# A change to a kernel

A Trainium2 kernel in raw Bass. Each change is traced through the code before it is run; then its result is given, and at the end why.

## The inputs

From the reference program:

~~~python
kernel_name = 'mk_xattn_seq_d4_seqx_r4_c736e4'
~~~

The reference program's inputs, by name, type and shape:

~~~text
x: float32 [8, 512, 256]
ctx_1024: float32 [8, 512, 256]
mask_SxS_fc0: float32 [512, 512]
L0_xattn_ln1_g: float32 [256]
L0_xattn_ln1_b: float32 [256]
L0_xattn_attn_qkv_w: float32 [768, 256]
L0_xattn_attn_qkv_b: float32 [768]
L0_xattn_attn_proj_w: float32 [256, 256]
L0_xattn_attn_proj_b: float32 [256]
L0_xattn_ln2_g: float32 [256]
L0_xattn_ln2_b: float32 [256]
L0_xattn_q_w: float32 [256, 256]
L0_xattn_q_b: float32 [256]
L0_xattn_k_w: float32 [256, 256]
L0_xattn_k_b: float32 [256]
L0_xattn_v_w: float32 [256, 256]
L0_xattn_v_b: float32 [256]
L0_xattn_ca_proj_w: float32 [256, 256]
L0_xattn_ca_proj_b: float32 [256]
L0_xattn_ln3_g: float32 [256]
L0_xattn_ln3_b: float32 [256]
L0_xattn_fc_w: float32 [1024, 256]
L0_xattn_fc_b: float32 [1024]
L0_xattn_proj_w: float32 [256, 1024]
L0_xattn_proj_b: float32 [256]
L1_xattn_Wq: float32 [256, 256]
L1_xattn_bq: float32 [256]
L1_xattn_Wk: float32 [256, 256]
L1_xattn_bk: float32 [256]
L1_xattn_Wv: float32 [256, 256]
L1_xattn_bv: float32 [256]
L1_xattn_Wo: float32 [256, 256]
L1_xattn_bo: float32 [256]
L1_xattn_ln_gamma: float32 [256]
L1_xattn_ln_beta: float32 [256]
L2_xattn_attn_ln_w: float32 [256]
L2_xattn_attn_ln_b: float32 [256]
L2_xattn_q_w: float32 [256, 256]
L2_xattn_q_b: float32 [256]
L2_xattn_k_w: float32 [256, 256]
L2_xattn_v_w: float32 [256, 256]
L2_xattn_v_b: float32 [256]
L2_xattn_o_w: float32 [256, 256]
L2_xattn_o_b: float32 [256]
L2_xattn_cross_ln_w: float32 [256]
L2_xattn_cross_ln_b: float32 [256]
L2_xattn_cq_w: float32 [256, 256]
L2_xattn_cq_b: float32 [256]
L2_xattn_ck_w: float32 [256, 256]
L2_xattn_cv_w: float32 [256, 256]
L2_xattn_cv_b: float32 [256]
L2_xattn_co_w: float32 [256, 256]
L2_xattn_co_b: float32 [256]
L2_xattn_mlp_ln_w: float32 [256]
L2_xattn_mlp_ln_b: float32 [256]
L2_xattn_fc1_w: float32 [1024, 256]
L2_xattn_fc1_b: float32 [1024]
L2_xattn_fc2_w: float32 [256, 1024]
L2_xattn_fc2_b: float32 [256]
L3_xattn_ln_g: float32 [256]
L3_xattn_ln_b: float32 [256]
L3_xattn_wq: float32 [256, 1024]
L3_xattn_bq: float32 [1024]
L3_xattn_wkv: float32 [256, 2048]
L3_xattn_bkv: float32 [2048]
L3_xattn_wo: float32 [1024, 256]
L3_xattn_bo: float32 [256]
~~~

## The kernel

This version passes the check below. Parts that the changes do not touch are left out, as marked.

~~~python
from contextlib import ExitStack
import numpy as np
import concourse.bass as bass
from concourse import mybir
F32 = mybir.dt.float32
F32R = mybir.dt.float32r
BF16 = mybir.dt.bfloat16
ALU = mybir.AluOpType
ACT = mybir.ActivationFunctionType
AX = mybir.AxisListType
P = 128
NB = 8
S = 512
E = 256
NT = S // P
NC = E // P
H = 16
HD = E // H
HS = 64
F = 4 * E
NF = F // P
EPS = 1e-5
NEG = -1e30
SELF0, CROSS0, MLP0, CROSS1, SELF2, CROSS2, MLP2, SELF3 = range(8)
ATTN = {SELF0: (False, True, False), CROSS0: (True, False, False), CROSS1: (True, False, False),
        SELF2: (False, False, True), CROSS2: (True, False, False)}
ATTN_NO = {s: n for n, s in enumerate(ATTN)}
CROSS_NO = {CROSS0: 0, CROSS1: 1, CROSS2: 2}
MLP_NO = {MLP0: 0, MLP2: 1}
UNITS = 2 * NB
G = 4
ROWS = 3 * HD + 2
R3 = H // 4
UNITS3 = R3 * NB
STEPS3 = 8
C_G, C_B = 0, 16
C_Q, C_K = 32, 42
C_Q3, C_K3 = 52, 60
C_V, C_F = 68, 76
N_COLS = 92
R_V, R_O = 0, 5
N_ROWS = 13
C_ID, C_MQ, C_MK = 0, P, 2 * P
BASE = 1
WCOLS = 4096
def program(nc, x_in, ctx_in, ctx_rows_in, masks_in, shapes_in, cols_in, rows_in, wts, out):
    es = ExitStack()
    with es:
        def sb(name, shape, dt=F32):
            return es.enter_context(nc.sbuf_tensor(name, shape, dt))
        def pb(name):
            return es.enter_context(nc.psum_tensor(name, [P, 512], F32))
        def sem(name):
            return es.enter_context(nc.semaphore(name))
        X = sb("X", [P, NB * NT, E])
        W = [sb("W_even", [P, WCOLS]), sb("W_odd", [P, WCOLS])]
        hot = nc.sbuf_base
        stk = sb("stk", [P, 32, S], F32R)
        hi = sb("hi", [P, 2, S], F32R)
        lo = sb("lo", [P, 2, S], F32R)
        misc = sb("misc", [P, 8, 512])
        V = sb("V", [P, 2, NT * H * 32])
        Pr = sb("Pr", [P, 2, G, S])
        sums = sb("sums", [P, 2, S])
# ... lines 65 to 70 stand in the diff
        ident = sb("ident", [P, P])
        identr = sb("identr", [P, P], F32R)
        shpb = sb("shpb", [P, 3 * P], BF16)
        shph = sb("shph", [P, 2, 3 * P], BF16)
        st6 = sb("st6", [P, NT, 6])
        mv = sb("mv", [P, NT, 2])
        rstd = sb("rstd", [P, 2, NT])
        mhalf = sb("mhalf", [P, NT])
        mx = sb("mx", [P, 2, 2, NT, G])
        mhl = sb("mhl", [P, 2, 2, NT, 2 * G], F32R)
        qabs = sb("qabs", [P, 4])
        qst = sb("qst", [P, 16])
        ctxT = misc[:, 0:4, :].rearrange("p (a c) n -> p a c n", a=2)
        ovs = misc[:, 4:6, :]
        raw = misc[:, 6:8, :]
        def last_stage(name, shape, at):
            return nc.alloc_sbuf_tensor_at(name, shape, F32, offset=hot + 4 * at)
        PT = last_stage("PT", [P, 2, 2, NT, S], 0)
        QK = last_stage("QK", [P, 2, 2, 2, S], 8192)
        AT_odd = last_stage("AT_odd", [P, 8, S], 12288)
        hcT_odd = last_stage("hcT_odd", [P, 2, NC, S], 16384)
        qk3_raw = last_stage("qk3_raw", [P, WCOLS], 0)
        Vh = V[:, :, :].rearrange("p a (t h c) -> p a t h c", t=NT, h=H)
        Vf = V[:, :, :].rearrange("p a n -> p (a n)")
        v3_n = 2 * NT * E
        V3 = Vf[:, 0:v3_n].rearrange("p (a t n) -> p a t n", a=2, t=NT)
        cT_even = Vf[:, v3_n:v3_n + NC * S].rearrange("p (c n) -> p c n", c=NC)
        hT3, cT3 = [hT, hcT_odd[:, 0]], [cT_even, hcT_odd[:, 1]]
        AT3 = [misc, AT_odd]
        later3 = sums[:, 0, :]
        mxf = mx[:, :, :, :, :].rearrange("p a b t g -> p (a b t g)")
        low3, total3, inv3 = (mxf[:, 2 * NT * n:2 * NT * (n + 1)].rearrange("p (t h) -> p t h", h=2) for n in range(3))
        h1T = V[:, :, :].rearrange("p a (b n) -> p (a b) n", n=S)
        ones = XH[:, 0, 0:P]
        shp = XH[:, 0:2, :].rearrange("p a n -> p (a n)")[:, 0:3 * P]
        half_shapes = sums[:, :, 0:3 * P]
        mask_q = W[0][:, 2048:4096].rearrange("p (t n) -> p t n", t=NT)
        mask_k = W[1][:, 2048:4096].rearrange("p (t n) -> p t n", t=NT)
        mask_hi, mask_lo = stk[:, 16:20, :], stk[:, 20:24, :]
        columns3 = Pr[:, 0, 0:2, :].rearrange("p a (k m) -> p (a k) m", m=P)
        MX = [pb("MX0"), pb("MX1")]
        ST = [pb("ST0"), pb("ST1")]
        OV = [pb("OV0"), pb("OV1")]
        LA = pb("LA")
        LB = pb("LB")
        LBt = LB[:, :].rearrange("p (t n) -> p t n", t=2)
        LAt = LA[:, :].rearrange("p (t n) -> p t n", t=2)
        FR = [MX[0], MX[1], ST[0], ST[1]]
        MAXB = [MX[0], MX[1], OV[1]]
        OUT = OV[0]
        S3, TP3 = [MX, ST], OV
        OUT3, JOB3 = LA, LB
        JOB3t = LBt
        def P3(qt, h):
            return Pr[:, qt // 2, 2 * (qt % 2) + h, :]
        x_loaded, consts_in = sem("x_loaded"), sem("consts_in")
        w_in = [sem(f"w_in{s}") for s in range(8)]
        w3_late = sem("w3_late")
        masks_loaded = sem("masks_loaded")
        ctx_rows_loaded = sem("ctx_rows_loaded")
        ctx_in_sem = [sem("ctx_even"), sem("ctx_odd")]
        brow_in = [sem("brow_even"), sem("brow_odd")]
        half_in, half_done = sem("half_in"), sem("half_done")
        shapes_done, pool_ready = sem("shapes_done"), sem("pool_ready")
        quant = sem("quant")
        quant_pe = sem("quant_pe")
        ln_stats, ln_mv, ln_pool, xh_ready = sem("ln_stats"), sem("ln_mv"), sem("ln_pool"), sem("xh_ready")
        la_full, la_free = sem("la_full"), sem("la_free")
        hi_done, wq_scaled = sem("hi_done"), sem("wq_scaled")
        stack_in = [[sem(f"stack_in{g}_{kind}") for kind in "kq"] for g in range(2)]
        mx_full, mx_red = sem("mx_full"), sem("mx_red")
        max_hi, max_split = sem("max_hi"), sem("max_split")
        mt_full, mt_evac = sem("mt_full"), sem("mt_evac")
        mrow_in = [sem("mrow_in0"), sem("mrow_in1")]
        st_full, st_masked, ex_done = sem("st_full"), sem("st_masked"), sem("ex_done")
        mask_split = sem("mask_split")
# ... lines 147 to 152 stand in the diff
            sem("fc_full"), sem("gelu_done"), sem("pr_full"), sem("pr_evac"), sem("ml_full"), sem("ml_evac"))
        bias3, later3_set, cols3_in, k3_apart = sem("bias3"), sem("later3_set"), sem("cols3_in"), sem("k3_apart")
        job3_full, job3_free = sem("job3_full"), sem("job3_free")
        sc3_full, low3_done, ex3_done, inv3_done = sem("sc3_full"), sem("low3_done"), sem("ex3_done"), sem("inv3_done")
        nm3_done, tp3_full = sem("nm3_done"), sem("tp3_full")
        tp3_evac = [sem("tp3_evac0"), sem("tp3_evac1")]
        pv3_done, at3_done, xb3_done = sem("pv3_done"), sem("at3_done"), sem("xb3_done")
        stored = sem("stored")
        pool_init, ones_set = sem("pool_init"), sem("ones_set")
        def wait(eng, s, v):
            if not isinstance(v, int) or v > 0:
                eng.wait_ge(s, v)
        QUANT_STEPS = 18
        JOINED = (CROSS0, SELF2, CROSS2)
        SCALED = {s: n + 1 for n, s in enumerate([*ATTN, SELF3])}
        def waits(eng, *pairs, apart=False):
            pairs = [(s, v if isinstance(v, int) else eng.to_reg(v)) for s, v in pairs]
            if apart and any(not isinstance(v, int) for _, v in pairs):
                eng.wait_ge(pool_ready, 1)
            for s, v in pairs:
                wait(eng, s, v)
        MASKED_BY_PE = (1, 2, 3)
        def brow_count(s):
            return 16 * sum(2 if x in ATTN_NO else 1 for x in range(s % 2, s + 1, 2))
        def addmask_of(s):
            return ATTN[s][2]
        def xt(b, t, n=1):
            return X[:, bass.ds(NT * b + t, n), :]
        def wq(s, m):
            return W[s % 2][:, 512 * m:512 * m + 512].rearrange("p (c o) -> p c o", c=NC)
        def stages(u):
            return dict(a=u < UNITS - 2, m=-1 <= u < UNITS - 1, b=0 <= u < UNITS, tail=u >= 1, op=u >= 2)
        def run_slots(eng, s, slot):
            for u in range(0 if s in JOINED else -2, 2):
                on = stages(u)
                if s in JOINED and u == 0:
                    on.update(tail=True, op=True)
                slot(u, u % 4, u // 2, (u // 2 + 1) // 2, on)
            with eng.Fori(0, 3) as k:
                for n in range(4):
                    slot(4 * k + (2 + n), (2 + n) % 4, 2 * k + (1 + n // 2), k + 1, stages(2 + n))
            for u in range(UNITS - 2, UNITS if s + 1 in JOINED else UNITS + 1):
                on = stages(u)
                if s + 1 in JOINED:
                    on.update(a=True, m=True)
                slot(u, u % 4, u // 2, (u // 2 + 1) // 2, on)
        def a_of(s, u, b):
            return (s + 1, b + 1 - NB) if isinstance(u, int) and u >= UNITS - 2 else (s, b + 1)
        def m_of(s, u):
            return s + 1 if isinstance(u, int) and u == UNITS - 1 else s
        def end_of(s, u, b):
            return (s - 1, NB - 1) if isinstance(u, int) and u == 0 else (s, b - 1)
# ... lines 205 to 224 left out
        class Unit3:
            def __init__(self, bs, r, k=0):
# ... lines 227 to 231 left out
                self.tail = R3 * bs + r >= 1
# ... lines 233 to 240 left out
        def run_slots3(eng, slot):
            slot(Unit3(-1, R3 - 1))
            for r in range(R3):
                slot(Unit3(0, r))
            with eng.Fori(0, (NB - 2) // 2) as k:
                for bs in (1, 2):
                    for r in range(R3):
                        slot(Unit3(bs, r, k))
            for bs, rs in ((NB - 1, range(R3)), (NB, (0,))):
                for r in rs:
                    slot(Unit3(bs, r))
        def norm3(b, which):
            return NB * SELF3 + 2 * b + which
        block = es.enter_context(nc.Block())
        @block.sync
        def _(sp):
            def load_weights(s):
                n = WCOLS if s in MLP_NO else WCOLS // 2
                sp.dma_start(W[s % 2][:, 0:n], wts[s]).then_inc(w_in[s], 16)
                if s in ATTN_NO:
                    r = R_V + ATTN_NO[s]
                    sp.dma_start(brow[:, s % 2, 0, :], rows_in[r:r + 1, :].broadcast_to([P, E])).then_inc(brow_in[s % 2], 16)
                load_output_bias(s)
            def load_output_bias(s):
                r = R_O + s
                sp.dma_start(brow[:, s % 2, 1, :], rows_in[r:r + 1, :].broadcast_to([P, E])).then_inc(brow_in[s % 2], 16)
            sp.dma_start(X[:, 0:NT, :], x_in[:, 0:NT, :]).then_inc(x_loaded, 16)
            sp.dma_start(cols[:, :], cols_in).then_inc(consts_in, 16)
            sp.dma_start(shp, shapes_in).then_inc(consts_in, 16)
            for h in range(2):
                sp.dma_start(cols3[HS * h:HS * h + HS, :], cols_in[h:P:2, C_Q3:C_Q3 + 16]).then_inc(cols3_in, 16)
            sp.dma_start(ident[:, :], shapes_in[:, C_ID:C_ID + P]).then_inc(consts_in, 16)
            for lo_p in (0, 64):
                for part in range(2):
                    sp.dma_start(half_shapes[lo_p:lo_p + 64, part, :],
                                 shapes_in[64 * part:64 * part + 64, :]).then_inc(half_in, 16)
            load_weights(0)
            sp.dma_start(X[:, NT:NB * NT, :], x_in[:, NT:NB * NT, :]).then_inc(x_loaded, 16)
            def load_ctx(b, par):
                sp.dma_start(ctxT[:, par, :, :], ctx_in[:, bass.ds(NC * b, NC), :]).then_inc(ctx_in_sem[par], 16)
            def attention(s):
                cross, causal, addmask = ATTN[s]
                n = ATTN_NO[s]
                def slot(u, c, b, p, on):
                    half, U, GB = c % 2, UNITS * n + u, NB * n + b
                    if isinstance(u, int) and u == 1:
                        load_next(s)
                    loads_ctx = not isinstance(u, int) or 2 <= u < UNITS - 2
                    if cross and half == 0 and loads_ctx:
                        sp.wait_ge(la_full, JOBS * (GB - 1) + J_K[1] + 1)
                        load_ctx(b + 1, 1 - c // 2)
                    if on["stack1"]:
# ... lines 293 to 300 stand in the diff
                        stack(U + 2, half, 0, GB + 1)
                    if on["b"]:
                        move(U, half, 0, GB)
                def stack(U, half, g, GBj):
                    free = (st_full, 32 * (U - 2) + 16 * (g + 1))
                    for kind, parts in ((0, (hi, lo, hi)), (1, (hi, hi, lo))):
                        parts_in = (la_free, JOBS * GBj + (J_K, J_Q)[kind][half] + 1)
                        waits(sp, *([free, parts_in] if kind == 0 else [parts_in]))
                        at = (8 if kind == 0 else 0) + G * g
                        for r, part in enumerate(parts):
                            lo_p = 64 * half + HD * r
                            sp.dma_start(stk[lo_p:lo_p + HD, at:at + G, :].bitcast(F32),
                                         part[64 * g:64 * g + 64, kind, :].bitcast(F32)).then_inc(stack_in[g][kind], 16)
                def max_rows(U, half, g):
                    sp.wait_ge(mt_evac, 2 * U + g + 1)
                    lo_p = 64 * half + 3 * HD
                    sp.dma_start(stk[lo_p:lo_p + 2, G * g:G * g + G, :].bitcast(F32),
                                 mrows[32 * g:32 * g + 2 * G, :]).then_inc(mrow_in[g], 16)
                def move(U, half, g, GBu):
                    waits(sp, (ov_evac, 2 * U + g + 1),
# ... lines 321 to 327 stand in the diff
                def with_stack1(u, c, b, p, on):
                    slot(u, c, b, p, dict(on, stack1=on["m"]))
                run_slots(sp, s, with_stack1)
            def layer3(s):
                for part in (2, 3):
                    sp.dma_start(W[0][:, 2048 * (part - 2):2048 * (part - 1)],
                                 wts[s][:, 2048 * part:2048 * part + 2048]).then_inc(w3_late, 16)
                def load_ctx_rows(b):
                    sp.dma_start(XH[:, :, :], ctx_rows_in[:, bass.ds(NT * b, NT), :]).then_inc(ctx_rows_loaded, 16)
                def slot(u):
                    if u.r == 0 and u.norm_next:
                        turned = JOB_NO[-1, R3 - 1, ("tx", 1)] if u.bs == 0 else JOB_NO[u.bs - 1, 2, ("tx", 1)] + 64 * u.k
                        sp.wait_ge(job3_full, turned + 1)
                        load_ctx_rows(u.b + 1)
                    if u.r == R3 - 1 and u.out:
                        sp.wait_ge(job3_free, job3(u, "o") + 1)
                        sp.dma_start(out[:, bass.ds(NT * (u.b - 1), NT), :], xt(u.b - 1, 0, NT)).then_inc(stored, 16)
                    if u.bs == NB:
                        for t in range(NT):
                            sp.wait_ge(job3_free, JOB_NO[NB, t, ("o", 0)] + 1)
                            sp.dma_start(out[:, NT * (NB - 1) + t:NT * (NB - 1) + t + 1, :], xt(NB - 1, t)).then_inc(stored, 16)
                load_ctx_rows(0)
                run_slots3(sp, slot)
                sp.wait_ge(stored, 16 * (NB - 1 + NT))
            def load_next(s):
                wait(sp, x_done, NB * s)
                if s + 1 < SELF3:
                    load_weights(s + 1)
                elif s + 1 == SELF3:
                    sp.dma_start(qk3_raw[:, :], wts[SELF3][:, 0:WCOLS]).then_inc(w_in[SELF3], 16)
                    load_output_bias(SELF3)
                if s == CROSS1:
                    sp.dma_start(mask_q, masks_in[:, 0:NT, :]).then_inc(masks_loaded, 16)
                    sp.dma_start(mask_k, masks_in[:, NT:2 * NT, :]).then_inc(masks_loaded, 16)
                if s + 1 in JOINED and s + 1 in CROSS_NO:
                    load_ctx(0, 0)
                    load_ctx(1, 1)
            sp.wait_ge(pool_ready, 1)
            for s in range(8):
                if s not in JOINED:
                    wait(sp, x_done, NB * s)
                if s not in ATTN:
                    load_next(s)
                if s in ATTN:
                    attention(s)
                elif s == SELF3:
                    layer3(s)
        @block.tensor
        def _(pe):
            def mm(o, l, r, start=True, stop=True):
                return nc.tensor.matmul(o, l, r, start=start, stop=stop)
# ... lines 379 to 386 left out
            def attention(s):
                n = ATTN_NO[s]
                def slot(u, c, b, p, on):
# ... lines 390 to 400 left out
                    for i in range(8):
                        g = i // 4
                        if on["m"] and i % 4 == 0:
                            for kind in range(2):
                                pe.wait_ge(stack_in[g][kind], 48 * (U + 2))
                        if on["b"] and i % 4 == 0:
                            pe.wait_ge(mrow_in[g], 16 * (U + 1))
                        for j in range(4):
# ... lines 409 to 417 left out
                            if at == (0, 1) and on["tail"]:
# ... lines 419 to 458 left out
                def max_tile(causal, U, half, i, qt):
# ... lines 460 to 462 left out
                    lo_p, k_n = 64 * half, P * (qt + 1) if causal else S
                    q = stk[lo_p:lo_p + 3 * HD, i, P * qt:P * qt + P]
                    last = mm(bank[:, 0:k_n], q, stk[lo_p:lo_p + 3 * HD, 8 + i, 0:k_n], True, not causal)
# ... lines 466 to 468 left out
                def score_tile(U, half, i, h):
                    _, causal, addmask = ATTN[s]
                    at, head, kt = 32 * U + 4 * i + h, G * (i // 4) + h, i % 4
# ... lines 472 to 474 left out
                    last = mm(ST[h % 2][:, q0:S], k, stk[lo_p:lo_p + ROWS, head, q0:S], True,
# ... lines 476 to 482 left out
                def add_later(o, lo_p, at):
                    rows = slice(lo_p, lo_p + 64)
                    for part in range(2):
                        last = mm(o, shph[rows, part, C_ID:C_ID + P], shph[rows, part, at:at + P], False, part == 1)
                    return last
                def values(causal, U, half, vpar, i):
# ... lines 489 to 493 left out
                    for h in range(G):
                        last = mm(OUT[32 * h:32 * h + 32, q0:S], Vh[:, vpar, kt, 8 * half + G * g + h, :], Pr[:, i % 2, h, q0:S],
                                  kt == 0, kt == NT - 1)
                    last.then_inc(pv_done, 1)
                def turn_max(U, half, g, ops):
                    pe.wait_ge(max_split, 2 * U + g + 1)
                    wait(pe, mt_evac, 2 * U + g)
                    wait(pe, op_evac, BASE + ops)
                    for t in range(NT):
                        last = nc.tensor.transpose(LB[0:2 * G, P * t:P * t + P], mhl[:, half, g, t, :].bitcast(F32), ident[:, :])
                    last.then_inc(mt_full, 1)
                def project_out(so, GBo, j, t, turned):
                    if t == 0:
                        pe.wait_ge(at_ready, BASE + 2 * (GBo + 1))
                        wait(pe, mt_evac, turned)
                        wait(pe, op_evac, BASE + 2 * GBo + j)
# ... lines 510 to 547 left out
            def layer3(s):
# ... lines 549 to 560 left out
                def slot(u):
# ... lines 562 to 565 left out
                    for t in range(STEPS3):
# ... lines 567 to 577 left out
                        if t < 2 and u.tail:
# ... lines 579 to 581 left out
                        if t == 2 and u.tail:
# ... lines 583 to 588 left out
                def scores(u, t):
                    pair, qt, T = t // NT, t % NT, u.step(t)
                    k_n, tok = P * (qt + 1), slice(P * qt, P * qt + P)
                    for h in range(2):
                        if not u.static or T >= 2:
                            pe.wait_ge(ex3_done, 2 * T - 3 + h)
                        rows = slice(HS * h, HS * h + HS)
                        q, k = (QK[rows, u.r % 2, pair, kind, :] for kind in (1, 0))
# ... lines 597 to 606 left out
                def values(u, pair):
# ... lines 608 to 611 left out
                    for kt in range(NT):
                        for h in range(2):
                            at = HS * (2 * pair + h)
                            last = mm(OUT3[HS * h:HS * h + HS, P * kt:S], V3[:, u.r % 2, kt, at:at + HS],
                                      PT[:, pair, h, kt, P * kt:S], kt == 0, kt == NT - 1)
# ... lines 617 to 619 left out
                def project(u, n):
                    free_bank(job3(u, "kq", n))
                    kind, bl = n % 2, 2 * ((u.r + 1) % R3) + n // 2
                    even = (u.bs + (u.r + 1) // R3) % 2
                    w, source = ((w_k, cT3[even]), (w_q, hT3[even]))[kind]
# ... lines 625 to 640 left out
                def project_out(u, part):
                    if part == 0:
                        pe.wait_ge(at3_done, 8 * u.b)
                        free_bank(job3(u, "o"))
                    last = out_tile((u.bs - 1) % 2, u.r, (4 * part, 4 * part + 4))
                    if part == 1:
# ... lines 647 to 683 left out
        def _(act):
# ... lines 685 to 687 left out
            def attention(s):
                cross, causal, addmask = ATTN[s]
                n = ATTN_NO[s]
                def slot(u, c, b, p, on):
                    half, U, GB1 = c % 2, UNITS * n + u, NB * n + b + 1
                    sa, _ = a_of(s, u, b)
                    for i in range(8):
                        for h in range(G):
# ... lines 696 to 698 left out
                            if at == (0, 2) and on["tail"]:
# ... lines 700 to 712 left out
                def high_part(sa, U, GBj, half, kind):
                    act.wait_ge(la_full, JOBS * GBj + (J_K, J_Q)[kind][half] + 1)
                    for g in range(2):
                        wait(act, stack_in[g][kind], 48 * (U + 2))
                    at = (C_K, C_Q)[kind] + 2 * ATTN_NO[sa] + half
                    nc.scalar.activation(hi[:, kind, :], LA[:, :], ACT.Identity, bias=cols[:, at:at + 1]).then_inc(hi_done, 1)
                def product_out(U, g):
                    act.wait_ge(pv_done, 8 * U + 4 * (g + 1))
                    wait(act, ov_moved[g], 32 * U)
                    nc.scalar.activation(ovs[:, g, :], OUT[:, :], ACT.Copy).then_inc(ov_evac, 1)
                def exp_tile(u, U, i, h):
# ... lines 724 to 730 left out
                    nc.scalar.activation(Pr[:, i % 2, h, q0:S], ST[h % 2][:, q0:S], ACT.Exp).then_inc(ex_done, 1)
                def rows_out(U, g):
                    act.wait_ge(mt_full, 2 * U + g + 1)
                    wait(act, mrow_in[g], 16 * U)
                    nc.scalar.activation(mrows[32 * g:32 * g + 2 * G, :], LB[0:2 * G, :], ACT.Copy).then_inc(mt_evac, 1)
# ... lines 736 to 755 left out
            def layer3(s):
                def slot(u):
# ... lines 758 to 761 left out
                    for t in range(STEPS3):
# ... lines 763 to 768 left out
                        if t < 2 and u.tail:
# ... lines 770 to 772 left out
                        if t == 2 and u.tail:
# ... lines 774 to 785 left out
                def projected(u, n):
                    act.wait_ge(job3_full, job3(u, "kq", n) + 1)
                    kind, bl = n % 2, 2 * ((u.r + 1) % R3) + n // 2
                    at = (8, 0)[kind] + bl
                    nc.scalar.activation(QK[:, (u.r + 1) % 2, n // 2, kind, :], JOB3[:, :], ACT.Identity,
# ... lines 791 to 809 left out
            act.wait_ge(pool_ready, 1)
            for s in range(8):
                if s not in JOINED:
                    wait(act, x_done, NB * s)
                if s in ATTN:
                    attention(s)
                elif s in MLP_NO:
                    mlp(s)
                else:
                    layer3(s)
        @block.vector
        def _(dve):
            def statistics(N, rows, t):
                if t == 0:
                    wait(dve, ln_mv, NT * N)
                nc.vector.bn_stats(st6[:, t, :], rows).then_inc(ln_stats, 1)
            def combine(N):
                waits(dve, (xh_ready, N), apart=True)
                for t in range(NT):
                    waits(dve, (ln_stats, NT * N + t + 1), apart=True)
                    nc.vector.bn_aggr(mv[:, t, :], st6[:, t, :]).then_inc(ln_mv, 1)
            def layer_norm(N, tile):
                for t in range(NT):
                    statistics(N, tile(t), t)
                combine(N)
            def layer_norm_x(N, b):
                layer_norm(N, lambda t: xt(b, t))
            def add_to_x(b, j, bank, done):
                nc.vector.tensor_tensor(xt(b, 2 * j, 2), bank, xt(b, 2 * j, 2), ALU.add).then_inc(done, 1)
            def attention(s):
                cross, causal, addmask = ATTN[s]
                n = ATTN_NO[s]
                def slot(u, c, b, p, on):
                    half, par = c % 2, c // 2
                    U, GB = UNITS * n + u, NB * n + b
                    sa, ba = a_of(s, u, b)
                    se, be = end_of(s, u, b)
                    if isinstance(u, int) and u == UNITS - 2 and on["a"]:
                        prepare(s + 1)
                    for i in range(8):
                        if on["m"] and i % 4 == 0:
                            wait(dve, max_split, 2 * (U + 1) - 3 + i // 4)
                        for j in range(4):
                            if on["m"]:
                                max_tile(m_of(s, u), U + 1, 1 - half, i, j)
                            if on["b"] and addmask and j not in MASKED_BY_PE:
                                add_mask(u, U, i, j)
                            at = (i, j)
                            if i == 0 and half == 0 and on["a"]:
                                if j == 0 and sa > 0:
                                    wait(dve, x_done, NB * (sa - 1) + ba + 1)
# ... lines 861 to 868 stand in the diff
                                dve.wait_ge(op_full, BASE + 2 * (GB - 1) + (1 if j == 0 else 2))
                                add_to_x(be, 0 if j == 0 else 1, LBt, op_evac)
                            if at in ((1, 1), (2, 1)) and half == 1 and on["a"]:
                                values_out(sa, GB + 1, 1 - par, i - 1)
                def max_tile(sm, U, half, i, qt):
                    _, causal, addmask = ATTN[sm]
                    at = 32 * U + 4 * i + qt
                    waits(dve, (mx_full, at + 1), apart=addmask)
                    bank, m = MAXB[(4 * i + qt) % 3], mx[:, half, i // 4, qt, i % 4:i % 4 + 1]
                    if addmask:
                        nc.vector.tensor_tensor_reduce(bank[:, :], bank[:, :], mask_q[:, qt, :], 1.0, -3.0e38,
                                                       ALU.add, ALU.max, m).then_inc(mx_red, 1)
                    else:
                        k_n = P * (qt + 1) if causal else S
                        nc.vector.tensor_reduce(m, bank[:, 0:k_n], AX.X, ALU.max).then_inc(mx_red, 1)
                def add_mask(u, U, i, h):
                    at = 32 * U + 4 * i + h
# ... lines 886 to 897 stand in the diff
                    nc.vector.scalar_tensor_tensor(lo[:, kind, :], LA[:, :], cols[:, at:at + 1], hi[:, kind, :].bitcast(F32),
                                                   ALU.add, ALU.subtract).then_inc(la_free, 1)
                def values_out(sa, GBj, vpar, j):
                    dve.wait_ge(la_full, JOBS * GBj + J_V + j + 1)
                    to = Vh[:, vpar, 2 * j:2 * j + 2, :, :].rearrange("p t h (d two) -> p t h d two", two=2)[:, :, :, :, 0]
                    bias = brow[:, sa % 2, 0:1, :].rearrange("p t (h d) -> p t h d", h=H).broadcast_to([P, 2, H, HD])
                    nc.vector.tensor_tensor(to, LAt[:, :, :].rearrange("p t (h d) -> p t h d", h=H), bias, ALU.add).then_inc(la_free, 1)
                run_slots(dve, s, slot)
            def mlp(s):
                m = MLP_NO[s]
                def batch(b, more):
                    if more:
                        layer_norm_x(NB * s + b + 1, b + 1)
                    for j in range(2):
                        dve.wait_ge(pr_full, 2 * (NB * m + b) + j + 1)
                        add_to_x(b, j, OV[j][:, :].rearrange("p (t n) -> p t n", t=2), pr_evac)
                layer_norm_x(NB * s, 0)
                batch(0, True)
                with dve.Fori(1, NB - 1) as b:
                    batch(b, True)
                batch(NB - 1, False)
            def scale_queries(s, w, scale):
                dve.wait_ge(w_in[s], 16)
                nc.vector.tensor_scalar(w, w, scale, None, ALU.mult).then_inc(wq_scaled, 1)
            def heads_apart(s):
                dve.wait_ge(w_in[s], 16)
                raw3 = qk3_raw[:, :].rearrange("p (x d two) -> p x two d", d=HS, two=2)
                apart = W[1][:, :].rearrange("p (x two d) -> p x two d", d=HS, two=2)
                half = WCOLS // (4 * HS)
                nc.vector.tensor_copy(apart[:, half:], raw3[:, half:]).then_inc(k3_apart, 1)
                nc.vector.tensor_scalar(apart[:, 0:half], raw3[:, 0:half], -HS ** -0.5, None, ALU.mult).then_inc(wq_scaled, 1)
            def quantize():
                w = W[CROSS1 % 2]
                up, down = Pr[:, 0, :, :], Pr[:, 1, :, :]
                gam, thr, neg = qst[:, 0:4], qst[:, 4:8], qst[:, 8:12]
                wm = w[:, 0:2048].rearrange("p (m n) -> p m n", m=4)
                dve.wait_ge(w_in[CROSS1], 16)
                nc.vector.tensor_reduce(qabs[:, :], wm, AX.X, ALU.add, apply_absolute_value=True).then_inc(quant, 4)
                dve.wait_ge(quant_pe, 1)
                nc.vector.tensor_scalar(gam, LA[:, 0:4], 1.0 / (E * E), None, ALU.mult).then_inc(quant, 1)
                dve.wait_ge(quant, 5)
                nc.vector.tensor_scalar(thr, gam, 1e-5, 0.5, ALU.add, ALU.mult).then_inc(quant, 1)
                dve.wait_ge(quant, 6)
                nc.vector.tensor_scalar(neg, thr, -1.0, None, ALU.mult).then_inc(quant, 1)
                dve.wait_ge(quant, 7)
                for k in range(4):
                    nc.vector.tensor_scalar(up[:, k, :], wm[:, k, :], thr[:, k:k + 1], gam[:, k:k + 1],
                                            ALU.is_gt, ALU.mult).then_inc(quant, 1)
                    nc.vector.tensor_scalar(down[:, k, :], wm[:, k, :], neg[:, k:k + 1], gam[:, k:k + 1],
                                            ALU.is_lt, ALU.mult).then_inc(quant, 1)
                dve.wait_ge(quant, 15)
                nc.vector.tensor_tensor(up, up, down, ALU.subtract).then_inc(quant, 1)
# ... lines 950 to 953 left out
            def layer3(s):
                def slot(u):
                    for t in range(STEPS3):
                        if t >= 1 and u.on:
                            invert(u, t - 1)
                        if t == 0 and u.tail:
                            invert(Unit3(*u.back()), STEPS3 - 1)
# ... lines 961 to 966 left out
                        if t < 2 and u.tail:
# ... lines 968 to 987 left out
                def smallest(u, t):
                    qt, T = t % NT, u.step(t)
                    k_n = P * (qt + 1)
                    for h in range(2):
                        waits(dve, (sc3_full, 2 * T + h + 1), apart=True)
                        bank = S3[h][t % 2][:, 0:k_n]
                        nc.vector.tensor_tensor_reduce(bank, bank, later3[:, S - k_n:S], 1.0, 3.0e38, ALU.add, ALU.min,
                                                       low3[:, qt, h:h + 1]).then_inc(low3_done, 1)
                def invert(u, t):
                    qt, T = t % NT, u.step(t)
                    dve.wait_ge(ex3_done, 2 * T + 2)
                    nc.vector.reciprocal(inv3[:, qt, :], total3[:, qt, :]).then_inc(inv3_done, 1)
# ... lines 1000 to 1022 left out
                nc.vector.tensor_copy(columns3, cols[:, C_V:C_V + 8].rearrange("p (k a) -> p k a", a=1).broadcast_to([P, 8, P])
                                      ).then_inc(bias3, 1)
                nc.vector.memset(later3[:, 0:S - P], 0.0).then_inc(later3_set, 1)
                nc.vector.tensor_scalar(later3[:, S - P:S], shpb[:, C_MQ:C_MQ + P], -1.0, None, ALU.mult).then_inc(later3_set, 1)
# ... lines 1027 to 1034 left out
            for n, done in enumerate((op_full, op_evac, at_ready)):
                nc.vector.memset(qst[:, n:n + 1], 0.0).then_inc(done, BASE)
# ... lines 1037 to 1042 left out
            def prepare(s):
# ... lines 1044 to 1047 left out
                scale_queries(s, W[s % 2][:, 0:512], HD ** -0.5)
# ... lines 1049 to 1056 left out
                if s in ATTN:
                    if s not in JOINED:
                        prepare(s)
                    attention(s)
                elif s in MLP_NO:
                    dve.wait_ge(brow_in[s % 2], brow_count(s))
                    mlp(s)
                else:
                    dve.wait_ge(brow_in[s % 2], brow_count(s))
                    heads_apart(s)
                    layer3(s)
        @block.gpsimd
        def _(pool):
            def layer_norm(N, rows, turned=None, turned_at=0):
                rows_scale(N)
                rows_centre(N, rows, turned, turned_at)
                rows_times(N)
            def rows_scale(N):
                waits(pool, (ln_mv, NT * (N + 1)),
                      (xh_ready, N), apart=True)
                nc.gpsimd.tensor_scalar(rstd[:, 0, :], mv[:, :, 1], EPS, None, ALU.add).then_inc(ln_pool, 1)
                pool.wait_ge(ln_pool, 3 * N + 1)
                nc.gpsimd.tensor_tensor(rstd[:, 1, :], rstd[:, 0, :], mhalf[:, :], ALU.pow).then_inc(ln_pool, 1)
            def rows_centre(N, rows, turned=None, turned_at=0):
                pool.wait_ge(ln_pool, 3 * N + 2)
                if turned is not None:
                    wait(pool, turned, turned_at)
                nc.gpsimd.tensor_tensor(XH[:, :, :], rows, mv[:, :, 0:1].broadcast_to([P, NT, E]),
                                        ALU.subtract).then_inc(ln_pool, 1)
            def rows_times(N):
                pool.wait_ge(ln_pool, 3 * N + 3)
                nc.gpsimd.tensor_tensor(XH[:, :, :], XH[:, :, :], rstd[:, 1, :].rearrange("p (t a) -> p t a", a=1).broadcast_to([P, NT, E]),
                                        ALU.mult).then_inc(xh_ready, 1)
            def add_bias(s, b):
                bias = brow[:, s % 2, 1:2, :].broadcast_to([P, NT, E])
                nc.gpsimd.tensor_tensor(xt(b, 0, NT), xt(b, 0, NT), bias, ALU.add).then_inc(x_done, 1)
            def split_max(half, g, hi_sem, lo_sem, at):
                nc.gpsimd.tensor_copy(mhl[:, half, g, :, 0:G], mx[:, half, g, :, :]).then_inc(hi_sem, 1)
                pool.wait_ge(hi_sem, at + 1)
                nc.gpsimd.tensor_tensor(mhl[:, half, g, :, G:2 * G], mx[:, half, g, :, :],
                                        mhl[:, half, g, :, 0:G].bitcast(F32), ALU.subtract).then_inc(lo_sem, 1)
            def attention(s):
                n = ATTN_NO[s]
                def slot(u, c, b, p, on):
                    half = c % 2
                    U, GB = UNITS * n + u, NB * n + b
                    if on["b"]:
                        maxima(U, half, 1)
                    if half == 0 and on["a"]:
                        sa, ba = a_of(s, u, b)
                        layer_norm(NB * sa + ba, xt(ba, 0, NT), la_full, JOBS * GB + 2)
# ... lines 1108 to 1114 stand in the diff
                        pool.wait_ge(op_evac, BASE + 2 * GB)
                        add_bias(*end_of(s, u, b))
                def maxima(U, half, g):
                    waits(pool, (mx_red, 32 * U + 16 * (g + 1)),
                          (mt_full, 2 * (U - 2) + g + 1), apart=True)
                    split_max(half, g, max_hi, max_split, 2 * U + g)
                run_slots(pool, s, slot)
            def mlp(s):
                m = MLP_NO[s]
                def batch(b, more):
                    if more:
                        layer_norm(NB * s + b + 1, xt(b + 1, 0, NT), ml_full, 2 * (NB * m + b + 1))
                    pool.wait_ge(pr_evac, 2 * (NB * m + b + 1))
                    add_bias(s, b)
                layer_norm(NB * s, xt(0, 0, NT))
                batch(0, True)
                with pool.Fori(1, NB - 1) as b:
                    batch(b, True)
                batch(NB - 1, False)
            def layer3(s):
                def slot(u):
                    for t in range(STEPS3):
                        if t >= 1 and u.on:
                            normalize(u, t - 1)
                        if t == 0 and u.tail:
                            normalize(Unit3(*u.back()), STEPS3 - 1)
                        if u.on and u.r == 0 and t == 2:
                            add_bias(u.b)
                        if u.turn and t < 3:
                            norm_part(u, t)
                def normalize(u, t):
                    qt, T = t % NT, u.step(t)
                    k_n = P * (qt + 1)
                    waits(pool, (inv3_done, T + 1), apart=True)
                    for h in range(2):
                        tile = P3(qt, h)[:, 0:k_n]
                        nc.gpsimd.tensor_scalar(tile, tile, inv3[:, qt, h:h + 1], None, ALU.mult).then_inc(nm3_done, 1)
                def norm_part(u, t):
                    N = norm3(u.b + 1, u.r - 1)
                    if t == 0:
                        rows_scale(N)
                    elif t == 1 and u.r == 1:
                        rows_centre(N, XH[:, :, :])
                    elif t == 1:
                        turned = JOB_NO[u.bs, 1, ("tc", 1)] + 64 * u.k
                        rows_centre(N, xt(u.b + 1, 0, NT), job3_full, turned + 1)
                    else:
                        rows_times(N)
                def add_bias(b):
                    bias = brow[:, s % 2, 1:2, :].broadcast_to([P, NT, E])
                    nc.gpsimd.tensor_tensor(xt(b, 0, NT), xt(b, 0, NT), bias, ALU.add).then_inc(xb3_done, 1)
# ... lines 1166 to 1181 left out
            nc.gpsimd.tensor_scalar(cols[:, C_Q:C_Q + 10], cols[:, C_Q:C_Q + 10], HD ** -0.5, None, ALU.mult).then_inc(pool_init, 1)
# ... lines 1183 to 1216 left out
def head_order():
    return np.arange(E).reshape(2, 2, G, HD).transpose(0, 1, 3, 2).reshape(-1)
def head_order3():
    return np.arange(H * HS).reshape(H // 2, 2, HS).transpose(0, 2, 1).reshape(-1)
def kernel(**inputs):
# ... lines 1222 to 1226 left out
    weights, cols, rows = [None] * 8, np.zeros((P, N_COLS), np.float32), np.zeros((N_ROWS, E), np.float32)
    def put(at, vector):
        cols[:, at:at + vector.size // P] = vector.reshape(-1, P).T
    for s, (g, o, qkv, wo, qkv_b, bo) in ATTN_NAMES.items():
# ... lines 1231 to 1240 left out
        rows[R_V + ATTN_NO[s]], rows[R_O + s] = v_b, a[bo]
        put(C_G + 2 * s, a[g])
        put(C_B + 2 * s, a[o])
    for s, (g, o, fw, fb, pw, pb_) in MLP_NAMES.items():
        weights[s] = np.concatenate([by_partition(a[fw].T), by_partition(a[pw].T)], axis=1)
        put(C_F + NF * MLP_NO[s], a[fb])
        rows[R_O + s] = a[pb_]
# ... lines 1248 to 1256 left out
    rows[R_O + SELF3] = a["L3_xattn_bo"]
# ... lines 1258 to 1260 left out
    arrays = {
        "x_t": a["x"].reshape(NB * NT, P, E).transpose(1, 0, 2),
        "ctx_t": a["ctx_1024"].transpose(2, 0, 1).reshape(NC, P, NB, S).transpose(1, 2, 0, 3).reshape(P, NB * NC, S),
        "ctx_rows": a["ctx_1024"].reshape(NB * NT, P, E).transpose(1, 0, 2),
        "masks": np.concatenate([m.reshape(NT, P, S).transpose(1, 0, 2) for m in (a["mask_SxS_fc0"], a["mask_SxS_fc0"].T)], axis=1),
        "shapes": np.concatenate([np.eye(P, dtype=np.float32), later, later.T], axis=1),
        "cols": cols,
        "rows": rows,
# ... lines 1269 to 1272 left out
    aps = {k: nc.dram_tensor("in_" + k, v.shape, F32, kind="ExternalInput").ap() for k, v in arrays.items()}
    out = nc.dram_tensor("out_x", (P, NB * NT, E), F32, kind="ExternalOutput").ap()
    program(nc, aps["x_t"], aps["ctx_t"], aps["ctx_rows"], aps["masks"], aps["shapes"], aps["cols"], aps["rows"],
            [aps[f"w{s}"] for s in range(8)], out)
    r = run_bass_kernel_spmd(nc, [{"in_" + k: v for k, v in arrays.items()}], core_ids=[0])
    return r.results[0]["out_x"].transpose(1, 0, 2).reshape(NB, S, E)
~~~

## The check

Each version is built for the chip and then run in the instruction-level simulator with its race detector on. The run must end, and the outputs must be finite and agree with the reference within bounds. A version can fail by a data race, a semaphore race, a deadlock, NaN or inf, wrong values, a read of memory that it has not written, or a refusal by the build. The simulator fills memory that was never written with NaN and refuses most reads of bytes that still belong to an earlier tile.

## Change 1, to the kernel above

~~~diff
--- before.py
+++ after.py
@@ -65,6 +65,8 @@
         XH = sb("XH", [P, NT, E])
         hT = sb("hT", [P, NC, S])
         mrows = sb("mrows", [P, S])
+        few = sb("few", [P, 2, 32])
+        spread = nc.dram_tensor("spread", (2, 2 * G, S), F32, kind="Internal").ap()
         cols = sb("cols", [P, N_COLS])
         cols3 = sb("cols3", [P, 16])
         brow = sb("brow", [P, 2, 2, E])
@@ -147,6 +149,7 @@
         pv_done, ov_evac = sem("pv_done"), sem("ov_evac")
         ov_moved = [sem("ov_moved0"), sem("ov_moved1")]
         recip_done, at_ready = sem("recip_done"), sem("at_ready")
+        spread_out, spread_in = sem("spread_out"), sem("spread_in")
         op_full, op_evac, x_done = sem("op_full"), sem("op_evac"), sem("x_done")
         v_ones = sem("v_ones")
         fc_full, gelu_done, pr_full, pr_evac, ml_full, ml_evac = (
@@ -293,8 +296,11 @@
                         stack(U + 1, 1 - half, 1, GB + half)
                     if on["tail"]:
                         move(U - 1, 1 - half, 1, GB - 1 + half)
+                        spread_rows(U - 1, 1 - half)
                     if on["b"]:
                         max_rows(U, half, 1)
+                    if on["tail"]:
+                        widen(U - 1, 1 - half)
                     if on["m"]:
                         max_rows(U + 1, 1 - half, 0)
                     if on["a"]:
@@ -321,7 +327,14 @@
                           (at_ready, BASE + U - 1),
                           (op_full, BASE + 2 * GBu))
                     sp.dma_start(raw[64 * g:64 * g + 64, half, :], ovs[0:P:2, g, :]).then_inc(ov_moved[g], 16)
-                    sp.dma_start(sums[64 * g:64 * g + 64, half, :], ovs[1:P:2, g, :]).then_inc(ov_moved[g], 16)
+                    sp.dma_start(few[64 * g:64 * g + 64, half, :], ovs[1:P:32, g, :].rearrange("h (c n) -> h c n", n=32)).then_inc(ov_moved[g], 16)
+                def spread_rows(U, half):
+                    sp.wait_ge(recip_done, U + 1)
+                    sp.dma_start(spread[half].rearrange("h (c n) -> (h c) n", n=32), few[:, half, :]).then_inc(spread_out, 16)
+                def widen(U, half):
+                    waits(sp, (spread_out, 16 * (U + 1)), (at_ready, BASE + U))
+                    rows = spread[half].rearrange("h (a n) -> h a n", a=1).broadcast_to([2 * G, HD, S])
+                    sp.dma_start(sums[:, half, :], rows).then_inc(spread_in, 16)
                 if cross and s not in JOINED:
                     load_ctx(0, 0)
                     load_ctx(1, 1)
@@ -861,8 +874,8 @@
                                 statistics(NB * sa + ba, xt(ba, j), j)
                             if at == (1, 0) and half == 0 and on["a"]:
                                 combine(NB * sa + ba)
-                            if at in ((3, 1), (3, 2), (4, 0), (4, 1)) and on["tail"]:
-                                invert(U, 1 - half, j - 1 if i == 3 else j + 2)
+                            if at == (1, 3) and on["tail"]:
+                                invert(U, 1 - half)
                             if at in (((5, 2), (6, 2)) if half == 0 else ((4, 0), (6, 0))) and on["a"]:
                                 low_part(sa, U, half, i - 5 if half == 0 else (i - 4) // 2)
                             if at in ((7, 0), (7, 3)) and half == 0 and on["op"]:
@@ -886,12 +899,10 @@
                     dve.wait_ge(st_full, at + 1)
                     nc.vector.tensor_tensor(ST[h % 2][:, :], ST[h % 2][:, :], mask_k[:, i % 4, :],
                                             ALU.add).then_inc(st_masked, 1)
-                def invert(U, half, j):
-                    if j == 0:
-                        dve.wait_ge(ov_moved[0], 32 * U)
-                        dve.wait_ge(ov_moved[1], 32 * U)
-                    part = sums[:, half, P * j:P * j + P]
-                    nc.vector.reciprocal(part, part).then_inc(recip_done, 1)
+                def invert(U, half):
+                    for g in range(2):
+                        dve.wait_ge(ov_moved[g], 32 * U)
+                    nc.vector.reciprocal(few[:, half, :], few[:, half, :]).then_inc(recip_done, 1)
                 def low_part(sa, U, half, kind):
                     dve.wait_ge(hi_done, 2 * (U + 2) + kind + 1)
                     at = (C_K, C_Q)[kind] + 2 * ATTN_NO[sa] + half
@@ -1108,7 +1119,7 @@
                     if on["m"]:
                         maxima(U + 1, 1 - half, 0)
                     if on["tail"]:
-                        pool.wait_ge(recip_done, 4 * U)
+                        pool.wait_ge(spread_in, 16 * U)
                         nc.gpsimd.tensor_tensor(raw[:, 1 - half, :], raw[:, 1 - half, :], sums[:, 1 - half, :],
                                                 ALU.mult).then_inc(at_ready, 1)
                     if half == 0 and on["op"]:
~~~

### Trace

1. Hunks in order.
 - `few` [P,2,32] fp32 in SBUF and `spread` (2,8,512) in DRAM are new.
 - Semaphores `spread_out` and `spread_in` are new.
 - SP slot: `spread_rows(U - 1, 1 - half)` after the tail `move`, and `widen(U - 1, 1 - half)` between the two `max_rows`.
 - `move`: the second DMA now fills `few` from 4 partitions instead of `sums` from 64.
 - DVE: one `invert` at (1,3) replaces four at (3,1)..(4,1), so `recip_done` rises by 1 per unit, not 4.
 - Pool: the multiply waits `spread_in, 16 * U` instead of `recip_done, 4 * U`.

2. Space. Bytes per partition: X 32768, W 32768, stk 65536, hi and lo 8192, misc, V and Pr 49152, sums, XH and hT 12288, mrows 2048, cols 368, cols3 64, brow 4096, ident and identr 1024, shpb 768, shph 1536, small tiles 1024. The total is 211632, and `few` adds 256 to reach 211888. The Trainium skill's SBUF page gives about 208 KiB usable, so about 1 KiB remains. The fixed-address overlays run from `hot` for 18432 floats, exactly stk, hi and lo, so `few` lies outside them. It fits.

3. Do the new DMA shapes map correctly? `few[64*g:64*g+64, half, :]` is [64,32] and the source `ovs[1:P:32, g, :]` viewed as h c n is [4,16,32], 2048 elements each. The kernel already pairs [16,4,512] with [64,512] in `stack`, so the two shapes need not match. The source takes partitions 1, 33, 65, 97 in dim 0 and later dims stay inside the 512-element row, as the SBUF rule demands. Result: few[64g+16h+c, n] = ovs[32h+1, 32c+n].

4. Is partition 32h+1 the right row? `values_out` writes values at index 0 of `two`; odd columns give the sum rows. The old code copied all sixteen odd rows of a head into 16 rows of `sums`, to face 16 value rows. Taking one and replicating it is equivalent provided all sixteen columns are ones; `v_ones` is set in lines left out, but the old use as one divisor per value row implies it.

5. Layout through DRAM. `spread[half]` as (h c) n is [128,32]; row 16r+c goes to spread[r, 32c..], with r = 4g+h. `widen` broadcasts [8,1,512] to [8,16,512] against `sums[:, half, :]` [128,512], so sums[16r+d] = row r. That is 64g+16h+d, the same place as before. The repeated elements are on the source side, which is allowed for a DMA.

6. Counts, unit 0 (slot u=1, U=1). `move(0,0)` ran in slot 0 and `move(0,1)` runs now, each adding two 16s to its `ov_moved[g]`. DVE `invert(1,·)` waits 32 on both. `recip_done` becomes 1, and `spread_rows(0)` waits 1. `spread_out` becomes 16 and `widen(0)` waits 16 and `at_ready` BASE+0. `spread_in` becomes 16; the pool waits 16. Middle, U=9: 288, 9, 144, 144. Joined start of n=1, u=0: U=16 gives unit 15 and waits of 512, 16, 256, 256; the counts never reset. A final slot u=16 has tail only, and all four engines still run it. No printed line other than the changed ones waits on `recip_done`; left-out lines cannot be checked for another.

7. Reuse of `few[half]` by `move(U)`, two units later. It waits `at_ready` BASE+U-1, so the multiply of unit U-2 is done; that waited `spread_in`, whose `widen(U-2)` waited `spread_out` 16*(U-1). Thus the DRAM store had finished reading `few`, and the reciprocal preceded it. Closed.

8. Reuse of `spread[half]`. `spread_rows(U)` follows the same `at_ready` wait in `move`, so the `widen(U-2)` read has completed. DMA read-after-write through DRAM needs a full completion count, not queue order; `(spread_out, 16 * (U + 1))` supplies it.

9. Reuse of `sums[half]`: `widen(U)` waits BASE+U, so multiplies through unit U-1 are complete, and U-2 was the last reader of that half. This also means at most one `widen` is in flight, so different transfers cannot fill `spread_in` for each other. `spread_out` is likewise waited before the next store. Neither new wait is ambiguous.

10. Could DVE at (1,3) lock up? It needs `move(U-1,1)`, hence `ov_evac` 2U from ACT at (0,2), hence PE's last values at (0,1) of the same slot. PE precedes DVE there by its own order. Before that move SP runs `stack(U+1,…,1)`, which needs `st_full` of unit U-1 and `la_free` from low parts made in the previous slot. At u=1 of a joined stage `load_next` waits `x_done`, finished by slot 0's `add_bias`, which needs only slot 0's DVE (7,3). No edge returns to DVE beyond (1,3).

11. Does SP waiting on `recip_done` before `max_rows(U, half, 1)` starve PE? PE needs `mrow_in[1]` at i=4. DVE reaches (1,3) using max and score tiles with i ≤ 1, which need only group 0 stacks and rows from the previous slot. PE is therefore free until i=4, and (1,3) comes first.

12. Does `widen` behind `max_rows(U,half,1)` close a loop? That needs `mt_evac` 2U+2: pool `maxima(U,half,1)` at slot start, then `turn_max`, then `rows_out`, which waits the previous slot's `mrow_in`. PE must emit this `turn_max` before its i=4 wait in any case. The pool's multiply already stood behind `maxima(U+1,…,0)`, which needs DVE's i<4 tiles. `project_out` waits `at_ready`; its exact step is in lines left out, but it already depended on that mid-slot multiply. `widen` stands before `max_rows(U+1,0)`, so it does not wait on a later LB turn.

13. The removed waits: four reciprocals and the pool's `recip_done` wait. The pool now reads `sums` written only by DMA, and `spread_in` covers it; `raw` is covered transitively through `ov_moved`, `recip_done`, `spread_out`. The early `half_shapes` use of `sums` precedes SP's first `move`, and `widen` comes later still. `later3` in the last stage is set by DVE; its guard lines are left out, but `at_ready` and `x_done` follow every last multiply.

14. Weighing: no fault is found. The riskiest access is the DRAM round trip, `widen` reading `spread` right after its store, closed by `(spread_out, 16 * (U + 1))`. Residual doubts are the unseen PE schedule and the builder's treatment of an Internal DRAM tensor. The forecast is a pass.

Verdict before the run: it passes the check (chance of passing: 83 in 100).

### Result

The version passed the check. It also gave the right result on a Trainium2 chip.

## Why change 1 passed

A near version failed with a semaphore race:

~~~text
SemaphoreRace: SP (I-941) increments semaphore 154:spread_in from 496 to 512 and is not ordered after Pool (I-37293)'s wait for it >= 496, which can be met by SP (I-927) (incremented it to 496) and also by this update: on hardware the wait may pass after either.
~~~

From that version to this one:

~~~diff
--- before.py
+++ after.py
@@ -333,5 +333,5 @@
                     sp.dma_start(spread[half].rearrange("h (c n) -> (h c) n", n=32), few[:, half, :]).then_inc(spread_out, 16)
                 def widen(U, half):
-                    sp.wait_ge(spread_out, 16 * (U + 1))
+                    waits(sp, (spread_out, 16 * (U + 1)), (at_ready, BASE + U))
                     rows = spread[half].rearrange("h (a n) -> h a n", a=1).broadcast_to([2 * G, HD, S])
                     sp.dma_start(sums[:, half, :], rows).then_inc(spread_in, 16)
~~~

The riskiest point is `spread_in`: every unit's `widen` raises the same semaphore by 16, and Pool waits `16 * U`. The Trainium skill's DMA page states the rule: when two DMAs in flight share a semaphore, the later one's early engine increments can satisfy a wait meant for the earlier one.

`waits(sp, (spread_out, 16 * (U + 1)), (at_ready, BASE + U))` keeps it right. Reaching BASE + U means the multiplies through unit U-1 are done, so Pool has already passed its wait for `spread_in` >= 16 * U when `widen(U)` starts.

The near version waited only on `spread_out`. Its message fits unit 31: I-941 takes `spread_in` from 496 to 512 while Pool's wait for 496, which belongs to unit 30, may still be open, and nothing orders it after I-927's increments to 496 either.

In slots with `on["b"]`, `max_rows(U, half, 1)` stands before `widen`. Its `mt_evac` wait follows Pool's `maxima(U, half, 1)`, which Pool issues after the previous slot's multiply, so an order exists there anyway. In the drain slot u = 16 of CROSS0 `on["b"]` is false and that order is gone. This is likely why the first report names 496. `move(U)` waits only for BASE + U - 1, one multiply too few. What the near version would give on a chip is not run.

The trace in hindsight. The forecast was right. Step 9 decided it: `at_ready` BASE + U leaves one `widen` in flight, so different transfers cannot fill `spread_in` for each other; the near version's message confirms that without this wait that order is missing.

Step 6 is false in "A final slot u=16 has tail only": `stages(16)` also gives `op`, since 16 >= 2. Its "all four engines" is also a miscount: SP, PE, ACT, DVE and Pool each print a branch on `on["tail"]`, which is five. The recounted byte total of 211888 and the semaphore values of step 6 hold.

Steps 10 to 12 leaned on PE and ACT lines that are left out; steps 4 and 13 did so for `v_ones` and `later3`. The pass settles for the simulator that no deadlock arises and that the Internal DRAM tensor builds; the chip run gave the right result.

To carry over. When successive DMAs raise one semaphore by 16 each and a consumer waits for each count, check that the engine issuing the next one first waits for proof that the consumer passed its wait on the previous count, or for the previous DMA's full count itself, and check the drain slots, where neighbouring waits that gave that order may be switched off.
